# A change to a kernel

A Trainium2 kernel in raw Bass. Each change is traced through the code before it is run; then its result is given, and at the end why.

## The inputs

From the reference program:

~~~python
kernel_name = 'mk_sandwich_d1_jaxref_r4_401f01'
_drawn_inputs = setup_inputs
def setup_inputs(seed: int=0):
    np.random.seed(seed)
    _w = jnp.asarray
    def _L0_attn_setup():
        import jax, jax.numpy as jnp
        import numpy as np
        EMBED_DIM = 256
        NUM_HEADS = 16
        HEAD_DIM = EMBED_DIM // NUM_HEADS
        BATCH = 2
        SEQ = 512
        key = jax.random.key(seed)
        ks = jax.random.split(key, 9)
        f16 = jnp.float16
        def w(k):
            return (jax.random.normal(k, (EMBED_DIM, EMBED_DIM), dtype=jnp.float32) * 0.02).astype(f16)
        def b(k):
            return (jax.random.normal(k, (EMBED_DIM,), dtype=jnp.float32) * 0.02).astype(f16)
        hidden = (jax.random.normal(ks[0], (BATCH, SEQ, EMBED_DIM), dtype=jnp.float32) * 0.5).astype(f16)
        return {'hidden_states': hidden, 'wq': w(ks[1]), 'bq': b(ks[2]), 'wk': w(ks[3]), 'bk': b(ks[4]), 'wv': w(ks[5]), 'bv': b(ks[6]), 'wo': w(ks[7]), 'bo': b(ks[8])}
    _L0_attn_in = _L0_attn_setup()
    def _L0_ffn_setup():
        import jax, jax.numpy as jnp
        import numpy as np
        D, F, E, K = (256, 688, 8, 2)
        key = jax.random.key(seed)
        k0, k1, k2, k3, k4 = jax.random.split(key, 5)
        s = 0.02
        x = jax.random.normal(k0, (2, 128, D), jnp.float32)
        Ws = jax.random.normal(k1, (D, E), jnp.float32) * s
        bs = jnp.zeros((E,), jnp.float32)
        Wg = jax.random.normal(k2, (E, D, F), jnp.float32) * s
        Wu = jax.random.normal(k3, (E, D, F), jnp.float32) * s
        Wd = jax.random.normal(k4, (E, F, D), jnp.float32) * s
        return {'x': x, 'Ws': Ws, 'bs': bs, 'Wg': Wg, 'Wu': Wu, 'Wd': Wd}
    _L0_ffn_in = _L0_ffn_setup()
    _d = {'L0_attn_hidden_states': _L0_attn_in['hidden_states'], 'L0_attn_wq': _L0_attn_in['wq'], 'L0_attn_bq': _L0_attn_in['bq'], 'L0_attn_wk': _L0_attn_in['wk'], 'L0_attn_bk': _L0_attn_in['bk'], 'L0_attn_wv': _L0_attn_in['wv'], 'L0_attn_bv': _L0_attn_in['bv'], 'L0_attn_wo': _L0_attn_in['wo'], 'L0_attn_bo': _L0_attn_in['bo'], 'L0_ffn_Ws': _L0_ffn_in['Ws'], 'L0_ffn_bs': _L0_ffn_in['bs'], 'L0_ffn_Wg': _L0_ffn_in['Wg'], 'L0_ffn_Wu': _L0_ffn_in['Wu'], 'L0_ffn_Wd': _L0_ffn_in['Wd']}
    _x0 = _d['L0_attn_hidden_states']
    _d['L0_attn_hidden_states'] = jax.random.normal(jax.random.fold_in(jax.random.key(seed), 1), (8, 512, 256), dtype=_x0.dtype)
    del _x0
    return _d
def setup_inputs(seed=0):
    import zlib
    import numpy as np
    out = dict(_drawn_inputs(seed))
    spreads = {'L0_ffn_bs': (0.0, 0.1)}
    factors = {}
    for name, (base, spread) in spreads.items():
        noise = np.random.default_rng([zlib.crc32(name.encode()), seed]).standard_normal(out[name].shape)
        drawn = base * np.exp(spread * noise) if base else spread * noise
        out[name] = jnp.asarray(drawn.astype(out[name].dtype))
    for name, factor in factors.items():
        out[name] = (out[name] * factor).astype(out[name].dtype)
    return out
~~~

## The kernel

This version passes the check below. Parts that the changes do not touch are left out, as marked.

~~~python
from contextlib import ExitStack
import concourse.bass as bass
from concourse import mybir
ALU = mybir.AluOpType
ACT = mybir.ActivationFunctionType
AX = mybir.AxisListType
F32 = mybir.dt.float32
F16 = mybir.dt.float16
BF16 = mybir.dt.bfloat16
U32 = mybir.dt.uint32
P = 128
B, T, D = 8, 512, 256
H, HD = 16, 16
KD = D // P
QT = T // P
G, J = 4, 4
NT = B * QT
E, F = 8, 688
FC = -(-F // P)
FR = F - (FC - 1) * P
TILES_OF = ((0,), (1, 3), (2,))
FILLS = [(j, tiles) for tiles in TILES_OF for j in range(J)]
S_FILLS = [(j, tiles) for tiles in ((2, 0), (1,), (3,)) for j in range(J)]
CUTS = len(TILES_OF)
NF = len(FILLS)
def width(key_tiles):
    return sum(T - P * kt for kt in key_tiles)
P_COL = {(kt, j): sum(width(tiles) for _, tiles in FILLS[:i]) + width(tiles[:m])
         for i, (j, tiles) in enumerate(FILLS) for m, kt in enumerate(tiles)}
P_COLS = sum(width(tiles) for _, tiles in FILLS)
TOP = 2
# ... lines 32 to 39 left out
GU_LAST = 2 * GU_UP
GU = GU_LAST + P // 2 + FR
# ... lines 42 to 44 left out
WSCALE = 256.0
HSCALE = 64.0
MASK = -10000.0
INV_SCALE = float(HD) ** 0.5
def hold(eng, sem, value, spare):
    eng.wait_ge(sem, value)
    eng.sem_inc(spare, 1)
class Chain:
    def __init__(self, eng, sem, spare):
        self.eng, self.sem, self.spare, self.base, self.n = eng, sem, spare, 0, 0
    def link(self, ins):
        ins.then_inc(self.sem, 1)
        self.n += 1
        hold(self.eng, self.sem, self.base + self.n, self.spare)
# ... lines 59 to 61 left out
    def settle(self):
        hold(self.eng, self.sem, self.base + self.n, self.spare)
    def rebase(self, base):
        self.base, self.n = base, 0
def build(nc, x, wq, wk, wv, wo, bq, bk, bv, bo, ws, bs, wg, wu, wd, out):
# ... lines 67 to 70 left out
    with outer:
        def sb(stack, name, shape, dt):
            return stack.enter_context(nc.sbuf_tensor(name, shape, dt))
        def sem(name):
            return outer.enter_context(nc.semaphore(name))
        spare = sem("spare")
        bank = [outer.enter_context(nc.psum_tensor(f"bank{i}", [P, 512], F32)) for i in range(8)]
        keep = {
            "ident": sb(outer, "ident", [P, P], F16),
            "gu": [sb(outer, f"gu_part{i}", [P, E * KD * GU], F16) for i in range(2)],
            "wd": [sb(outer, f"wd_part{i}", [P, E * FC * D], F16) for i in range(2)],
            "slot": sb(outer, "slot", [P, QT, TOP], U32),
            "rows": sb(outer, "rows", [P, QT, TOP, W // 2], F32),
            "scattered": sem("scattered"),
            "fill": sb(outer, "fill", [P, E], F32),
            "first": sb(outer, "first", [P, E], F32),
        }
        attention(nc, sb, sem, spare, bank, keep, x, wq, wk, wv, wo, bq, bk, bv, bo, ws, bs, wg, wu, wd,
# ... lines 89 to 91 left out
        experts(nc, sb, sem, spare, bank, keep, x1_all, x1_in, x1_dram, xs_dram, ys_dram)
        combine(nc, sb, sem, spare, x1_all, x1_in, ys_dram, out)
    return nc
def scatter_rows(gp, keep, xs_dram, part, parts):
    n = TOP * QT
    for i in range(part * n // parts, (part + 1) * n // parts):
        t, r = i // TOP, i % TOP
        gp.indirect_dma_start(
            out=xs_dram[:, :], in_=keep["rows"][:, t, r, :], in_offset=None,
            out_offset=bass.IndirectOffsetOnAxis(ap=keep["slot"][:, t, r:r + 1], axis=0),
        ).then_inc(keep["scattered"], 16)
def attention(nc, sb, sem, spare, bank, keep, x, wq, wk, wv, wo, bq, bk, bv, bo, ws, bs, wg, wu, wd,
# ... lines 104 to 106 left out
    ident = keep["ident"]
    stack = ExitStack()
    with stack:
        wq_sb = sb(stack, "wq_sb", [P, KD, G, P], F16)
        wk_sb = sb(stack, "wk_sb", [P, KD, G, P], F16)
        wv_sb = sb(stack, "wv_sb", [P, KD, D], F16)
        wo_sb = sb(stack, "wo_sb", [P, KD, D], F16)
# ... lines 114 to 119 left out
        ws_f = sb(stack, "ws_f", [P, KD, E], F32)
        ws_r = sb(stack, "ws_r", [P, KD, E], F32)
        ws_part = sb(stack, "ws_part", [P, KD, 3, E], BF16)
        bs_sb = sb(stack, "bs_sb", [P, E], F32)
        mask = sb(stack, "mask", [P, T], F16)
# ... lines 125 to 131 stand in the diff
        xn = sb(stack, "xn", [P, QT, D], F16)
        xnT = sb(stack, "xnT", [P, KD, T], F16)
        qT = sb(stack, "qT", [P, G, T], F16)
        kT = sb(stack, "kT", [P, G, T], F16)
        va = sb(stack, "va", [P, G, QT, J, HD + 1], F16)
        v16 = sb(stack, "v16", [P, QT, J * HD], F16)
# ... lines 138 to 140 left out
        rden = sb(stack, "rden", [P, QT, J], F32)
        att = sb(stack, "att", [P, QT, D], F16)
        attT = sb(stack, "attT", [P, KD, T], F16)
        y = sb(stack, "y", [P, QT, D], F16)
        x1 = sb(stack, "x1", [P, QT, D], F16)
        stats = sb(stack, "stats", [P, QT, 6], F32)
        mv = sb(stack, "mv", [P, QT, 2], F16)
        veps = sb(stack, "veps", [P, QT], F16)
# ... lines 149 to 156 stand in the diff
        topf = sb(stack, "topf", [P, QT, TOP], F32)
        pick = [sb(stack, f"pick{r}", [P, QT, E], F32) for r in range(TOP)]
        both = sb(stack, "both", [P, QT, E], F16)
# ... lines 160 to 162 left out
        wts = sb(stack, "wts", [P, QT, TOP], F32)
        row = sb(stack, "row", [P, QT, E], F32)
        prow = [sb(stack, f"prow{r}", [P, QT, E], F32) for r in range(TOP)]
        slotf = sb(stack, "slotf", [P, QT, TOP], F32)
        rows16 = keep["rows"][:, :, :, :].bitcast(F16)
        slot, xn2 = keep["slot"], rows16[:, :, 0, 0:D]
        ids = sb(stack, "ids", [P, QT, TOP], F32)
# ... lines 170 to 174 left out
        OUT = PV_BANK[:, :].rearrange("p (t j c) -> p t j c", t=QT, j=J)
# ... lines 176 to 179 left out
        x_in = sem("x_in")
# ... lines 181 to 183 left out
        zero_ready = sem("zero_ready")
        bias_ready = sem("bias_ready")
        var_ready = sem("var_ready")
# ... lines 187 to 190 left out
        xn_ready = sem("xn_ready")
# ... lines 192 to 199 left out
        s_mm = sem("s_mm")
        s_max = sem("s_max")
        st_mm = sem("st_mm")
        p_ready = sem("p_ready")
# ... lines 204 to 209 left out
        x1_ready = sem("x1_ready")
# ... lines 211 to 215 left out
        logit_out = sem("logit_out")
# ... lines 217 to 221 left out
        slot_ready = sem("slot_ready")
        xn2_free = sem("xn2_free")
# ... lines 224 to 226 left out
        copy_ready = sem("copy_ready")
        zeros_out = sem("zeros_out")
        dve_chain = sem("dve_chain")
# ... lines 230 to 240 stand in the diff
        AT_FINISH = ((1, 4), (1, 6), (1, 7), (1, 8), (1, 9), (1, 10), (1, 10), (1, 11),
                     (2, 0), (2, 1), (2, 2), (2, 3), (2, 4), (2, 5), (2, 6), (2, 7), (2, 10), (2, 11))
# ... lines 243 to 255 stand in the diff
        def q_uses(grp, in_last):
            return 5 + 2 * grp if not in_last else 5 + 2 * LAST + (grp - LAST)
        with nc.Block() as block:
            @block.sync
# ... lines 260 to 287 stand in the diff
                                 (wo_sb[:, :, :], wo), (bq16[:, :], bq), (bk16[:, :], bk),
                                 (bv_sb[:, :], bv.partition_broadcast(P)),
                                 (bo_sb[:, :], bo.partition_broadcast(P)),
# ... lines 291 to 309 stand in the diff
                sp.wait_ge(zeros_out, 16)
            @block.gpsimd
            def _(pool):
                gp = nc.gpsimd
# ... lines 314 to 320 stand in the diff
                                base=TOP * B * T + E * TS, channel_multiplier=TS // P, **any_f))
                ch.link(gp.iota(ids[:, :, :], [[TOP * P, QT], [1, TOP]], base=0, channel_multiplier=TOP, **any_f))
                pool.sem_inc(ids_ready, 1)
                ch.link(gp.iota(iota8[:, :], [[1, E]], base=0, channel_multiplier=0,
                                allow_small_or_imprecise_dtypes=True))
                ch.link(gp.iota(keep["fill"][:, :], [[REGION, E]], base=0, channel_multiplier=0,
                                allow_small_or_imprecise_dtypes=True))
                ch.link(gp.iota(keep["first"][:, :], [[REGION, E]], base=0, channel_multiplier=0,
                                allow_small_or_imprecise_dtypes=True))
                for part in keep["gu"]:
                    ch.link(gp.memset(part[:, :].rearrange("p (r c) -> p r c", c=GU)[:, :, GU_LAST + FR:GU_LAST + P // 2],
                                      0.0))
                ch.link(gp.memset(ident[:, :], 0.0))
                ch.link(gp.affine_select(out=ident[:, :], in_=ident[:, :], compare_op=ALU.not_equal, fill=1.0,
                                         base=0, pattern=[[-1, P]], channel_multiplier=1))
                ch.link(gp.memset(before[:, :], 0.0))
                ch.link(gp.affine_select(out=before[:, :], in_=before[:, :], compare_op=ALU.is_ge, fill=1.0,
                                         base=0, pattern=[[-1, P]], channel_multiplier=1))
                ch.link(gp.memset(mask[:, :], 0.0))
                diagonal = mask[:, T - P:T]
                ch.link(gp.affine_select(out=diagonal, in_=diagonal, compare_op=ALU.is_ge,
                                         fill=MASK * INV_SCALE, base=0, pattern=[[-1, P]], channel_multiplier=1))
                for g in range(G):
                    last = gp.memset(va[:, g, :, :, HD:HD + 1], 1.0)
                    if g < G - 1:
# ... lines 346 to 369 stand in the diff
                    for kt in tiles:
                        at = P_COL[kt, 0] - P_COL[tiles[0], 0]
                        diagonal = banks[:, :, at:at + P]
# ... lines 373 to 418 stand in the diff
                pool.sem_inc(xn2_free, 1)
                rsqrt(3 * B - 1)
            @block.scalar
            def _(act):
                sc = nc.scalar
                act.wait_ge(w_in, 16 * 10)
                sc.activation(bq_sb[:, :], bq16[:, :], ACT.Copy).then_inc(bias_ready, 1)
                sc.activation(bk_sb[:, :], bk16[:, :], ACT.Copy).then_inc(bias_ready, 1)
                act.wait_ge(bias_ready, 2)
                m16 = M16.rearrange("p (k t) -> p k t", k=KD)
                def take_xnT(b):
                    act.wait_ge(xnT_mm, b + 1)
                    sc.activation(xnT[:, :, :], m16, ACT.Copy).then_inc(xnT_ready, 1)
                def take_q(use, g):
                    act.wait_ge(q_mm, use + 1)
                    sc.activation(qT[:, g, :], Q_BANK[:, :], ACT.Identity, bias=bq_sb[:, g:g + 1]).then_inc(q_out, 1)
                def take_k(grp, g):
                    act.wait_ge(k_mm, grp + 1)
                    sc.activation(kT[:, g, :], K_BANK[:, :], ACT.Identity, bias=bk_sb[:, g:g + 1]).then_inc(k_out, 1)
# ... lines 438 to 449 stand in the diff
                def take_xn2T(b):
                    act.wait_ge(xn2T_mm, b + 1)
                    sc.activation(attT[:, :, :], m16, ACT.Copy).then_inc(xn2T_out, 1)
                def copy_rows(b):
                    act.wait_ge(xn2_ready, b + 1)
                    sc.activation(rows16[:, :, 1, 0:D], xn2, ACT.Copy).then_inc(copy_ready, 1)
                def weight(b):
                    act.wait_ge(dif_ready, b + 1)
                    sc.activation(e1[:, :], dif[:, :], ACT.Exp).then_inc(e1_ready, 1)
                def batch(b, first, in_last):
                    for g in range(G):
                        grp = G * b + g
                        for i, (j, tiles) in enumerate(FILLS):
                            lo, hi = P_COL[tiles[0], j], P_COL[tiles[0], j] + width(tiles)
                            act.wait_ge(st_mm, NF * grp + i + 1)
                            act.wait_ge(pv_mm, NF * grp + i + 1)
                            sc.activation(pT[:, lo:hi], ST_BANK[i % 2][:, 0:hi - lo], ACT.Exp,
                                          scale=1.0 / INV_SCALE).then_inc(p_ready, 1)
                            if i == AT_MAXIMA + 1 and not (in_last and g == G - 1):
                                take_q_max(q_uses(grp, in_last), (g + 1) % G)
                            if i == 2 and g == 1 and not first:
                                take_attT(b - 1)
                            if i == AT_XN2_T + 1 and g == 3 and not first:
                                take_xn2T(b - 1)
                            if i == AT_XN2_T + 3 and g == 3 and not first:
                                copy_rows(b - 1)
                            if i == AT_NEXT_T + 1 and g == 0 and not in_last:
# ... lines 477 to 499 stand in the diff
                weight(B - 1)
            @block.vector
            def _(dve):
# ... lines 503 to 509 stand in the diff
                v.tensor_copy(spares.bitcast(U32)[:, :, :, D // 2], spare_ids[:, :, :]).then_inc(spare_ready, 1)
                v.memset(nmax[:, 0, :, :], 0.0).then_inc(p_ready, 2)
                v.memset(nmax[:, 1, :, :], 0.0).then_inc(pv_mm, NF)
                HALVES = (range(QT // 2), range(QT // 2, QT))
                def norm_stats(src, half):
                    for t in HALVES[half]:
                        last = v.bn_stats(stats[:, t, :], src[:, t, :])
                    if half:
                        ch.mark(last)
                def norm_moments(n):
# ... lines 520 to 522 left out
                    last.then_inc(var_ready, 1)
                def norm_centre(src, n, half):
                    if half == 0:
                        dve.wait_ge(var_ready, n + 1)
                    for t in HALVES[half]:
                        last = v.tensor_scalar(cen[:, t, :], src[:, t, :], mv[:, t, 0:1], None, ALU.subtract)
                    if half:
                        last.then_inc(cen_ready, 1)
                def norm_scale(dst, n, half):
# ... lines 532 to 534 left out
                    for t in HALVES[half]:
                        last = v.tensor_scalar(dst[:, t, :], cen[:, t, :], rstd[:, t:t + 1], None, ALU.mult)
                    return last
                def take_v(grp, g):
                    dve.wait_ge(v_mm, grp + 1)
                    v.tensor_copy(v16[:, :, :], M_BANK[:, 0:QT * J * HD].rearrange("p (t c) -> p t c", t=QT)
                                  ).then_inc(v16_ready, 1)
                    dve.wait_ge(v16_ready, grp + 1)
                    for t in range(QT):
                        last = v.tensor_tensor(va[:, g, t, :, 0:HD],
                                               v16[:, t, :].rearrange("p (j d) -> p j d", j=J),
                                               bv_sb[:, 64 * g:64 * (g + 1)].rearrange("p (j d) -> p j d", j=J), ALU.add)
                    last.then_inc(v_out, 1)
# ... lines 548 to 554 stand in the diff
                            out=unused[:, i % 2, at:at + n], in0=S_BANK[i % 2][:, at:at + n], in1=mask[:, T - n:T],
                            scale=-1.0, scalar=3.0e38, op0=ALU.add, op1=ALU.min,
                            accum_out=nmax[:, g % 2, qt, 32 * j + HD:32 * j + HD + 1])
                        at += n
                    last.then_inc(s_max, 1)
                def take_att(grp, g):
                    dve.wait_ge(pv_mm, NF * (grp + 2))
                    o = PV_BANK[:, :].rearrange("p (t j c) -> p t j c", t=QT, j=J)
                    ch.link(v.reciprocal(rden[:, :, :], o[:, :, :, HD]))
                    for t in range(QT):
                        last = v.tensor_tensor(att[:, t, 64 * g:64 * (g + 1)].rearrange("p (j d) -> p j d", j=J),
                                               o[:, t, :, 0:HD],
                                               rden[:, t, :].unsqueeze(2).broadcast_to([P, J, HD]), ALU.mult)
# ... lines 568 to 578 left out
                def add_x(b):
# ... lines 580 to 582 left out
                    v.tensor_tensor(x1[:, :, :], xr_sb[:, :, :], y[:, :, :], ALU.add).then_inc(x1_ready, 1)
                def finish(b, n, at):
# ... lines 585 to 602 left out
                    elif at in (11, 12):
                        if at == 11:
                            dve.wait_ge(x1_ready, b + 1)
# ... lines 606 to 610 left out
                    elif at in (16, 17):
                        if at == 16:
                            dve.wait_ge(xn2_free, b + 1)
# ... lines 614 to 616 left out
                def route(b, at):
                    if at == 0:
                        dve.wait_ge(logit_mm, b + 1)
# ... lines 620 to 626 stand in the diff
                    elif at == 2:
                        ch.settle()
                        v.tensor_tensor(dif[:, :], top[:, :, 1], top[:, :, 0], ALU.subtract).then_inc(dif_ready, 1)
# ... lines 630 to 632 left out
                    elif at == 3:
                        ch.settle()
                        ch.mark(v.tensor_copy(topf[:, :, :], topi[:, :, 0:TOP]))
                    elif at == 4:
                        ch.settle()
                        for r in range(TOP):
                            last = v.tensor_tensor(pick[r][:, :, :], iota8[:, :].unsqueeze(1).broadcast_to([P, QT, E]),
                                                   topf[:, :, r:r + 1].broadcast_to([P, QT, E]), ALU.is_equal)
# ... lines 641 to 645 left out
                def slots(b, at):
                    if at == 0:
                        dve.wait_ge(rank_mm, b + 1)
                        ch.mark(v.tensor_tensor(row[:, :, :], RANKS,
                                                keep["fill"][:, :].unsqueeze(1).broadcast_to([P, QT, E]), ALU.add))
                        dve.wait_ge(e1_ready, b + 1)
                        ch.mark(v.tensor_scalar(den[:, :], e1[:, :], 1.0, None, ALU.add))
                    elif at == 1:
                        ch.settle()
                        v.tensor_tensor(keep["fill"][:, :], keep["fill"][:, :], TOTAL, ALU.add).then_inc(rank_out, 1)
                        v.reciprocal(wts[:, :, 0], den[:, :])
                        for r in range(TOP):
                            last = v.tensor_tensor(prow[r][:, :, :], row[:, :, :], pick[r][:, :, :], ALU.mult)
                        ch.mark(last)
                    elif at == 2:
                        ch.settle()
                        v.tensor_tensor(wts[:, :, 1], e1[:, :], wts[:, :, 0], ALU.mult)
                        for r in range(TOP):
                            last = v.reduce_sum(slotf[:, :, r], prow[r][:, :, :], AX.X)
                        ch.mark(last)
                    elif at == 3:
# ... lines 667 to 669 left out
                        v.tensor_copy(keep["rows"][:, :, :, D // 2 + 1], wts[:, :, :]
                                      ).then_inc(slot_ready, 1)
                        ch.mark(v.tensor_scalar(ids[:, :, :], ids[:, :, :], float(TOP * T), None, ALU.add))
                def next_norm(b, n, at, first=False):
                    if at in (0, 1):
                        if at == 0:
                            dve.wait_ge(x_in, 16 * b + 16)
# ... lines 677 to 681 left out
                    elif at in (5, 6):
# ... lines 683 to 685 left out
                        if at == 6:
                            last.then_inc(xn_ready, 1)
                def batch(b, first, in_last):
                    for g in range(G):
                        grp = G * b + g
                        ahead = not (in_last and g >= 2)
                        if ahead:
                            dve.wait_ge(q_mm, 4 + 2 * grp)
                        for i in range(NF):
                            if ahead:
                                maxima(grp + 2, (g + 2) % G, i)
                            if i == AT_TAKE_ATT and not (first and g == 0):
                                if g == 1 and not first:
                                    dve.wait_ge(attT_mm, b)
                                take_att(grp - 1, (g - 1) % G)
                            for n, at in enumerate(AT_NEXT_NORM):
                                if at == (g, i) and not in_last:
                                    next_norm(b + 1, 1 if first else 3 * b - 1, n)
                            for n, at in enumerate(AT_FINISH):
                                if at == (g, i) and not first:
                                    finish(b - 1, 3 * b - (1 if in_last else 0), n)
                            for n, at in enumerate(AT_ROUTE):
                                if at == (g, i) and not first:
                                    route(b - 1, n)
                            for n, at in enumerate(AT_SLOTS):
                                if at == (g, i) and not first:
                                    slots(b - 1, n)
                        if not in_last:
                            take_v(grp + G, g)
# ... lines 715 to 721 left out
                dve.wait_ge(pv_mm, NF)
                for i in range(NF):
                    maxima(0, 0, i)
                take_v(G - 1, G - 1)
                for i in range(NF):
                    maxima(1, 1, i)
                for n in range(3):
                    src = ws_f if n == 0 else ws_r
# ... lines 730 to 743 stand in the diff
                for at in range(len(AT_ROUTE)):
                    route(B - 1, at)
                for at in range(len(AT_SLOTS)):
                    slots(B - 1, at)
            @block.tensor
            def _(pe):
                mm = nc.tensor.matmul
                def transpose4(src, signal):
                    for k in range(KD):
                        for t in range(QT):
                            last = nc.tensor.transpose(M16[:, T * k + P * t:T * k + P * (t + 1)],
                                                       src[:, t, P * k:P * (k + 1)], ident[:, :])
                    last.then_inc(signal, 1)
                def project_q(g):
                    for k in range(KD):
                        last = mm(Q_BANK[:, :], wq_sb[:, k, g, :], xnT[:, k, :], start=(k == 0), stop=(k == KD - 1))
                    last.then_inc(q_mm, 1)
                def project_k(g):
                    for k in range(KD):
                        last = mm(K_BANK[:, :], wk_sb[:, k, g, :], xnT[:, k, :], start=(k == 0), stop=(k == KD - 1))
                    last.then_inc(k_mm, 1)
                def project_v(g):
                    for t in range(QT):
                        for k in range(KD):
                            last = mm(M_BANK[:, 64 * t:64 * (t + 1)], xnT[:, k, P * t:P * (t + 1)],
                                      wv_sb[:, k, 64 * g:64 * (g + 1)], start=(k == 0), stop=(k == KD - 1))
                    last.then_inc(v_mm, 1)
                def scores_qk(g, i):
# ... lines 772 to 777 left out
                    last.then_inc(s_mm, 1)
# ... lines 779 to 792 left out
                def values(grp, g, i):
                    j, tiles = FILLS[i]
                    if j == 0:
                        pe.wait_ge(cut_ready, CUTS * grp + i // J + 1)
# ... lines 797 to 827 left out
                def batch(b, first, in_last):
                    for g in range(G):
                        grp = G * b + g
                        ahead = not (in_last and g >= 2)
                        pe.wait_ge(q_out, 4 + 2 * grp if not (in_last and g) else q_uses(grp, True))
                        if ahead:
                            pe.wait_ge(k_out, grp + 3)
                        for i in range(NF):
                            pe.wait_ge(p_ready, NF * grp + i + 1)
                            scores_kq(g, i)
                            if ahead:
                                pe.wait_ge(s_max, NF * (grp + 2) + i - 1)
# ... lines 840 to 862 left out
                            if i == AT_PROJECT_OUT and g == 1 and not first:
                                pe.wait_ge(q_out, q_uses(grp, in_last))
                                pe.wait_ge(k_out, grp + 4 if not in_last else G * B)
                                project_out(b - 1)
                            if i == AT_MAXIMA and not (in_last and g == G - 1):
                                if g == 1 and not first:
                                    pe.wait_ge(y_out, 2 * b - 1)
                                pe.wait_ge(s_max, NF * (grp + 2))
                                pe.wait_ge(q_out, q_uses(grp, in_last))
                                add_maxima((g + 1) % G)
                            if i == AT_NEXT_T and g == 0 and not in_last:
                                pe.wait_ge(xn_ready, b + 2)
# ... lines 875 to 887 left out
                        for i in range(NF - PV_LAG, NF):
                            values(grp, g, i)
                        if not in_last:
# ... lines 891 to 898 left out
                pe.wait_ge(xn_ready, 1)
# ... lines 900 to 912 left out
                def first_scores(grp):
                    pe.wait_ge(k_out, grp + 1)
                    for i in range(NF):
                        n = NF * grp + i
# ... lines 917 to 921 left out
                pe.wait_ge(q_out, G - 1)
                first_scores(0)
                pe.wait_ge(s_max, NF)
# ... lines 925 to 934 stand in the diff
                pe.wait_ge(xn2_ready, B)
                transpose4(xn2, xn2T_mm)
                pe.wait_ge(y_out, 2 * B)
                logits(B - 1)
                ranks(B - 1)
def experts(nc, sb, sem, spare, bank, keep, x1_all, x1_in, x1_dram, xs_dram, ys_dram):
# ... lines 941 to 945 left out
    CP = FC // 2
    M_MAX = B * T // TS
    ident, gu_part, wd_part = keep["ident"], keep["gu"], keep["wd"]
    stack = ExitStack()
    with stack:
# ... lines 951 to 956 left out
        count = sb(stack, "count", [P, E], F32)
# ... lines 958 to 971 left out
        xT = [sb(stack, f"xT{j}", [P, KD, TS], F16) for j in range(2)]
# ... lines 973 to 1007 left out
        with nc.Block() as block:
            @block.sync
            def _(sp):
# ... lines 1011 to 1020 left out
                sp.wait_ge(keep["scattered"], 16 * TOP * QT * B)
# ... lines 1022 to 1034 left out
            def _(pool):
                gp = nc.gpsimd
                any_f = dict(allow_small_or_imprecise_dtypes=True)
                gp.iota(iota_m[:, :], [[TS, M_MAX]], base=0, channel_multiplier=0, **any_f).then_inc(consts, 1)
                gp.iota(iota_i[:, :], [[1, NTILE]], base=0, channel_multiplier=0, **any_f).then_inc(consts, 1)
                gp.memset(one8[:, :], 1.0).then_inc(consts, 1)
# ... lines 1041 to 1058 left out
            def _(act):
                sc = nc.scalar
# ... lines 1061 to 1064 left out
                def tile(i, j, is_last):
                    def silu(n):
                        rows, c, cols, gate, _ = block_of(n)
# ... lines 1068 to 1070 left out
                    def high(n):
                        rows, c, cols, _, _ = block_of(n)
                        act.wait_ge(hid_ready, NB * i + n + 1)
                        act.wait_ge(down_mm, i + 1)
                        sc.activation(h1[rows, c, cols], hid[rows, c, cols], ACT.Copy).then_inc(h1_ready, 1)
# ... lines 1076 to 1091 left out
            def _(dve):
                v = nc.vector
                dve.sem_inc(y_ready, 1)
# ... lines 1095 to 1116 left out
                def tile(h, j, first):
# ... lines 1118 to 1123 left out
                    def hidden(n):
                        rows, c, cols, _, other = block_of(n)
                        dve.wait_ge(silu_ready, NB * i + n + 1)
                        v.scalar_tensor_tensor(hid[rows, c, cols], other, HSCALE / WSCALE, act_g[rows, c, cols],
                                               ALU.mult, ALU.mult).then_inc(hid_ready, 1)
                    def low(n):
                        rows, c, cols, _, _ = block_of(n)
# ... lines 1131 to 1154 left out
            def _(pe):
# ... lines 1156 to 1163 left out
                def up(i, j, c, col):
                    last = None
                    for half in range(2):
# ... lines 1167 to 1175 left out
                        for dst, at, width in sources:
                            for s in range(2 * KD):
                                k, part = s // 2, s % 2
# ... lines 1179 to 1214 left out
                pe.sem_inc(down_mm, 1)
# ... lines 1216 to 1225 left out
def combine(nc, sb, sem, spare, x1_all, x1_in, ys_dram, out):
# ... lines 1227 to 1231 left out
    stack = ExitStack()
    with stack:
# ... lines 1234 to 1247 left out
        var_ready = sem("var_ready3")
# ... lines 1249 to 1253 left out
        with nc.Block() as block:
            @block.sync
            def _(sp):
# ... lines 1257 to 1261 left out
                for j in range(2):
                    sp.sem_inc(stored[j], 16)
# ... lines 1264 to 1275 left out
            def _(pool):
                gp = nc.gpsimd
                gp.memset(eps[:, :], LN_EPS).then_inc(eps_ready, 1)
                pool.sem_inc(fin, 2)
# ... lines 1280 to 1288 left out
            def _(act):
                act.wait_ge(eps_ready, 1)
                def root(h, r):
                    act.wait_ge(var_ready, RING * h + r + 1)
# ... lines 1293 to 1311 left out
            def _(dve):
                v = nc.vector
                ch = Chain(dve, cchain, spare)
                def step(h, r, first=False, early=False, last=False):
# ... lines 1316 to 1334 left out
                    if not last:
                        for t in range(TT):
                            done = v.bn_aggr(mv[r][:, t, :], stats[r][:, t, :])
                        done.then_inc(var_ready, 1)
                    if not first:
                        v.scalar_tensor_tensor(shift[before][:, :], mv[before][:, :, 0], -1.0, rstd[before][:, :],
                                               ALU.mult, ALU.mult).then_inc(shift_ready, 1)
                dve.sem_inc(cchain, 1)
# ... lines 1343 to 1383 left out
~~~

## The check

Each version is built for the chip and then run in the instruction-level simulator with its race detector on. The run must end, and the outputs must be finite and agree with the reference within bounds. A version can fail by a data race, a semaphore race, a deadlock, NaN or inf, wrong values, a read of memory that it has not written, or a refusal by the build. The simulator fills memory that was never written with NaN and refuses most reads of bytes that still belong to an earlier tile.

## Change 1, to the kernel above

~~~diff
--- before.py
+++ after.py
@@ -125,7 +125,6 @@
         before = sb(stack, "before", [P, P], F16)
         ones = sb(stack, "ones", [P, P], F16)
         power = sb(stack, "power", [P, 2, QT], F32)
-        wscale = sb(stack, "wscale", [P, 1], F32)
         iota8 = sb(stack, "iota8", [P, E], F32)
         x_sb = sb(stack, "x_sb", [P, QT, D], F16)
         xr_sb = sb(stack, "xr_sb", [P, QT, D], F16)
@@ -149,8 +148,7 @@
         std = sb(stack, "std", [P, QT], F16)
         cen = sb(stack, "cen", [P, QT, D], F16)
         rstd = sb(stack, "rstd", [P, QT], F32)
-        st_gu = sb(stack, "st_gu", [P, KD * F], F32)
-        st_d = sb(stack, "st_d", [P, FC * D], F32)
+        stage = [sb(stack, f"stage{j}", [P, FC * D], F32) for j in range(2)]
         logit = sb(stack, "logit", [P, QT, E], F32)
         top = sb(stack, "top", [P, QT, E], F32)
         topi = sb(stack, "topi", [P, QT, E], U32)
@@ -230,11 +228,9 @@
         ws_chain = sem("ws_chain")
         v16_ready = sem("v16_ready")
         y16_ready = sem("y16_ready")
-        g_in = sem("g_in")
-        d_in = sem("d_in")
-        u_in = sem("u_in")
+        piece_in = [sem(f"piece_in{j}") for j in range(2)]
         hi_ready = sem("hi_ready")
-        mul_ready = sem("mul_ready")
+        scaled_ready = sem("scaled_ready")
         lo_ready = sem("lo_ready")
         AT_TAKE_ATT, AT_MAXIMA, AT_PROJECT_OUT, AT_NEXT_T, AT_XN2_T, AT_RANKS = 4, 6, 4, 9, 0, 9
         AT_NEXT_NORM = ((0, 0), (0, 1), (0, 2), (0, 3), (0, 4), (0, 6), (0, 7))
@@ -243,13 +239,24 @@
         AT_ROUTE = ((3, 4), (3, 5), (3, 6), (3, 6), (3, 7), (3, 8))
         AT_SLOTS = ((3, 9), (3, 10), (3, 11), (3, 11))
         AT_SCATTER = ((1, 0), (1, 1))
-        STEPS = 17
         LAST = G * (B - 1)
-        def places(b, which, part):
+        PIECES = 3 * E
+        EARLY = 6
+        PIECES_AT = {(b, g): tuple(range(EARLY + 2 * (G * b + g), min(EARLY + 2 * (G * b + g) + 2, PIECES)))
+                     for b in range(B) for g in range(G)}
+        def stage_of(n):
+            which = n % 3
             if which == 1:
-                return ((keep["wd"][part][:, bass.ds(b * (FC * D), FC * D)], st_d[:, :]),)
-            dst = keep["gu"][part][:, bass.ds(b * (KD * GU), KD * GU)].rearrange("p (k c) -> p k c", k=KD)
-            src = st_gu[:, :].rearrange("p (k f) -> p k f", k=KD)
+                return stage[n % 2][:, :]
+            return stage[n % 2][:, 0:KD * F]
+        def landed(n):
+            return sum(16 * (2 if m % 3 == 1 else 1) for m in range(n % 2, n + 1, 2))
+        def places(n, part):
+            e, which = n // 3, n % 3
+            if which == 1:
+                return ((keep["wd"][part][:, e * (FC * D):(e + 1) * (FC * D)], stage_of(n)),)
+            dst = keep["gu"][part][:, e * (KD * GU):(e + 1) * (KD * GU)].rearrange("p (k c) -> p k c", k=KD)
+            src = stage_of(n).rearrange("p (k f) -> p k f", k=KD)
             at, last_at = (0, GU_LAST) if which == 0 else (GU_UP, GU_LAST + P // 2)
             return ((dst[:, :, at:at + GU_UP], src[:, :, 0:GU_UP]),
                     (dst[:, :, last_at:last_at + FR], src[:, :, GU_UP:F]))
@@ -260,28 +267,32 @@
             def _(sp):
                 def load_x(dst, b, signal):
                     sp.dma_start(dst[:, :, :], x_v[b, :, :, :]).then_inc(signal, 16)
-                def load_gu(src, e, signal):
-                    sp.dma_start(st_gu[:, :].rearrange("p (k f) -> p k f", k=KD),
-                                 src[e, :, :].rearrange("(k p) f -> p k f", p=P)).then_inc(signal, 16)
-                def load_d(e):
-                    sp.dma_start(st_d[:, 0:(FC - 1) * D].rearrange("p (c d) -> p c d", c=FC - 1),
-                                 wd[e, 0:(FC - 1) * P, :].rearrange("(c p) d -> p c d", p=P)).then_inc(d_in, 16)
-                    sp.dma_start(st_d[0:FR, (FC - 1) * D:FC * D], wd[e, (FC - 1) * P:F, :]).then_inc(d_in, 16)
-                def batch(b, first, in_last, more_x):
-                    hold(sp, lo_ready, 3 * b + 1, spare)
-                    load_gu(wu, b, u_in)
-                    if not first:
-                        hold(sp, x1_ready, b, spare)
+                def load_piece(n):
+                    e, which, signal = n // 3, n % 3, piece_in[n % 2]
+                    if n >= 2:
+                        sp.wait_ge(lo_ready, n - 1)
+                    if which == 1:
+                        st = stage[n % 2]
+                        sp.dma_start(st[:, 0:(FC - 1) * D].rearrange("p (c d) -> p c d", c=FC - 1),
+                                     wd[e, 0:(FC - 1) * P, :].rearrange("(c p) d -> p c d", p=P)).then_inc(signal, 16)
+                        sp.dma_start(st[0:FR, (FC - 1) * D:FC * D], wd[e, (FC - 1) * P:F, :]).then_inc(signal, 16)
+                    else:
+                        sp.dma_start(stage_of(n).rearrange("p (k f) -> p k f", k=KD),
+                                     (wg, None, wu)[which][e, :, :].rearrange("(k p) f -> p k f", p=P)
+                                     ).then_inc(signal, 16)
+                def batch(b):
+                    first_piece = PIECES_AT[b, 0][0] + 2 if PIECES_AT[b, 0] else PIECES
+                    if b:
+                        sp.wait_ge(x1_ready, b)
                         sp.dma_start(x1_v[b - 1, :, :, :], x1[:, :, :]).then_inc(x1_out, 16)
                     load_x(xr_sb, b, xr_in)
-                    if not in_last:
-                        hold(sp, xn_ready, b + 2, spare)
-                        if more_x:
-                            load_x(x_sb, b + 2, x_in)
-                        hold(sp, lo_ready, 3 * b + 2, spare)
-                        load_d(b + 1)
-                        hold(sp, lo_ready, 3 * b + 3, spare)
-                        load_gu(wg, b + 1, g_in)
+                    for n in range(first_piece, min(first_piece + 2, PIECES)):
+                        load_piece(n)
+                    if b < B - 2:
+                        sp.wait_ge(xn_ready, b + 2)
+                        load_x(x_sb, b + 2, x_in)
+                    for n in range(first_piece + 2, min(first_piece + 8, PIECES)):
+                        load_piece(n)
                 sp.sem_inc(x1_out, 16)
                 load_x(x_sb, 0, x_in)
                 for dst, src in ((wq_sb[:, :, :, :], wq), (wk_sb[:, :, :, :], wk), (wv_sb[:, :, :], wv),
@@ -291,19 +302,18 @@
                                  (ws_f[:, :, :], ws.rearrange("(k p) e -> p k e", p=P)),
                                  (bs_sb[:, :], bs.partition_broadcast(P))):
                     sp.dma_start(dst, src).then_inc(w_in, 16)
-                load_gu(wg, 0, g_in)
+                load_piece(0)
                 sp.wait_ge(zero_ready, 1)
-                load_d(0)
+                load_piece(1)
                 sp.wait_ge(xn_ready, 1)
                 load_x(x_sb, 1, x_in)
                 sp.wait_ge(spare_ready, 1)
                 sp.dma_start(xs_dram[E * REGION:, :].rearrange("(e p t) w -> p e (t w)", p=P, t=TS // P),
                              spares.bitcast(F32).rearrange("p e t w -> p e (t w)")).then_inc(zeros_out, 16)
-                batch(0, True, False, True)
-                with sp.Fori(1, B - 2) as b:
-                    batch(b, False, False, True)
-                batch(B - 2, False, False, False)
-                batch(B - 1, False, True, False)
+                for n in range(2, EARLY + 2):
+                    load_piece(n)
+                for b in range(B):
+                    batch(b)
                 sp.wait_ge(x1_ready, B)
                 sp.dma_start(x1_v[B - 1, :, :, :], x1[:, :, :]).then_inc(x1_out, 16)
                 sp.wait_ge(x1_out, 16 * B + 16)
@@ -314,7 +324,6 @@
                 ch = Chain(pool, pool_const, spare)
                 ch.link(gp.memset(power[:, 0, :], 0.5))
                 ch.link(gp.memset(power[:, 1, :], -1.0))
-                ch.link(gp.memset(wscale[:, :], WSCALE))
                 ch.link(gp.memset(ones[:, :], 1.0))
                 any_f = dict(allow_small_or_imprecise_dtypes=True)
                 ch.link(gp.iota(spare_ids[:, :, :], [[TS, SPARE_TILES + 1], [1, TS // P]],
@@ -346,24 +355,19 @@
                         ch.link(last)
                 last.then_inc(const_ready, 1)
                 def rsqrt(n):
-                    hold(pool, var_ready, n + 1, spare)
+                    pool.wait_ge(var_ready, n + 1)
                     gp.tensor_scalar(veps[:, :], mv[:, :, 1], LN_EPS16, None, ALU.add).then_inc(veps_ready, 1)
                     pool.wait_ge(veps_ready, n + 1)
                     gp.tensor_tensor(std[:, :], veps[:, :], power[:, 0, :], ALU.pow).then_inc(std_ready, 1)
                     pool.wait_ge(std_ready, n + 1)
                     gp.tensor_tensor(rstd[:, :], std[:, :], power[:, 1, :], ALU.pow).then_inc(rstd_ready, 1)
-                def scale_stage(b, which):
-                    stage, n, count = (st_gu, st_d, st_gu)[which], (KD * F, FC * D, KD * F)[which], 3 * b + which
-                    pool.wait_ge(hi_ready, count + 1)
-                    gp.tensor_tensor(stage[:, :], stage[:, :], wscale[:, 0:1].broadcast_to([P, n]),
-                                     ALU.mult).then_inc(mul_ready, 1)
-                def rest(b, which):
-                    hold(pool, mul_ready, 3 * b + which + 1, spare)
-                    for (dst, src), (high, _) in zip(places(b, which, 1), places(b, which, 0)):
+                def low_part(n):
+                    pool.wait_ge(scaled_ready, n + 1)
+                    for (dst, src), (high, _) in zip(places(n, 1), places(n, 0)):
                         last = gp.tensor_tensor(dst, src, high, ALU.subtract)
                     last.then_inc(lo_ready, 1)
                 def cut(grp, c):
-                    hold(pool, p_ready, NF * grp + J * (c + 1) + 2, spare)
+                    pool.wait_ge(p_ready, NF * grp + J * (c + 1) + 2)
                     tiles = TILES_OF[c]
                     at = P_COL[tiles[0], 0]
                     banks = pT[:, at:at + J * width(tiles)].rearrange("p (j n) -> p j n", j=J)
@@ -373,46 +377,36 @@
                         last = gp.affine_select(out=diagonal, in_=diagonal, compare_op=ALU.is_ge, fill=0.0, base=0,
                                                 pattern=[[0, J], [1, P]], channel_multiplier=-1)
                     last.then_inc(cut_ready, 1)
-                def batch(b, first, in_last, scattering):
+                def batch(b):
+                    first, in_last, scattering = b == 0, b == B - 1, b >= 2
                     for g in range(G):
                         for c in range(CUTS):
                             cut(G * b + g, c)
                             at = (g, c)
+                            if c < len(PIECES_AT[b, g]):
+                                low_part(PIECES_AT[b, g][c])
                             if at == (0, 0) and not in_last:
                                 rsqrt(1 if first else 3 * b - 1)
-                            if at == (0, 1):
-                                scale_stage(b, 0)
-                            if at == (0, 2):
-                                rest(b, 0)
                             if at == (1, 0) and scattering:
-                                hold(pool, slot_ready, b - 1, spare)
-                                hold(pool, copy_ready, b - 1, spare)
+                                pool.wait_ge(slot_ready, b - 1)
+                                pool.wait_ge(copy_ready, b - 1)
                             if at in AT_SCATTER and scattering:
                                 scatter_rows(gp, keep, xs_dram, AT_SCATTER.index(at), len(AT_SCATTER))
                             if at == (1, 2) and not first:
                                 rsqrt(3 * b - (1 if in_last else 0))
-                            if at == (2, 0):
-                                if scattering:
-                                    pool.wait_ge(keep["scattered"], 16 * TOP * QT * (b - 1))
-                                    pool.sem_inc(xn2_free, 1)
-                                scale_stage(b, 1)
+                            if at == (2, 0) and scattering:
+                                pool.wait_ge(keep["scattered"], 16 * TOP * QT * (b - 1))
+                                pool.sem_inc(xn2_free, 1)
                             if at == (2, 1) and not first:
                                 rsqrt(3 * b + 1 - (1 if in_last else 0))
-                            if at == (2, 2):
-                                rest(b, 1)
-                            if at == (3, 0):
-                                scale_stage(b, 2)
-                            if at == (3, 1):
-                                rest(b, 2)
                 pool.sem_inc(xn2_free, 1)
                 rsqrt(0)
-                batch(0, True, False, False)
-                batch(1, False, False, False)
-                with pool.Fori(2, B - 1) as b:
-                    batch(b, False, False, True)
-                batch(B - 1, False, True, True)
-                hold(pool, slot_ready, B - 1, spare)
-                hold(pool, copy_ready, B - 1, spare)
+                for n in range(EARLY):
+                    low_part(n)
+                for b in range(B):
+                    batch(b)
+                pool.wait_ge(slot_ready, B - 1)
+                pool.wait_ge(copy_ready, B - 1)
                 scatter_rows(gp, keep, xs_dram, 0, 1)
                 rsqrt(3 * B - 2)
                 pool.wait_ge(keep["scattered"], 16 * TOP * QT * (B - 1))
@@ -438,12 +432,14 @@
                 def take_q_max(use, g):
                     act.wait_ge(q_mm, use + 1)
                     sc.activation(qT[:, g, :], Q_BANK[:, :], ACT.Copy).then_inc(q_out, 1)
-                def part(b, which):
-                    signal, amount = ((g_in, 16), (d_in, 32), (u_in, 16))[which]
-                    act.wait_ge(signal, amount * b + amount)
-                    for dst, src in places(b, which, 0):
+                def high_part(n):
+                    act.wait_ge(piece_in[n % 2], landed(n))
+                    for dst, src in places(n, 0):
                         last = sc.activation(dst, src, ACT.Copy, scale=WSCALE)
                     last.then_inc(hi_ready, 1)
+                def scale_stage(n):
+                    act.wait_ge(hi_ready, n + 1)
+                    sc.activation(stage_of(n), stage_of(n), ACT.Copy, scale=WSCALE).then_inc(scaled_ready, 1)
                 def take_attT(b):
                     act.wait_ge(attT_mm, b + 1)
                     sc.activation(attT[:, :, :], m16, ACT.Copy).then_inc(attT_out, 1)
@@ -477,23 +473,29 @@
                                 take_xnT(b + 1)
                             if i == 7 and g == 3 and not first:
                                 weight(b - 1)
-                            if i == 4 and g < 3:
-                                part(b, g)
+                            if i in (3, 7) and i // 4 < len(PIECES_AT[b, g]):
+                                high_part(PIECES_AT[b, g][i // 4])
+                            if i in (4, 8) and i // 4 <= len(PIECES_AT[b, g]):
+                                scale_stage(PIECES_AT[b, g][i // 4 - 1])
                         if not in_last:
                             take_q(q_uses(grp, False) + 1, g)
                             take_k(grp + G, g)
                 take_xnT(0)
-                act.wait_ge(zeros_out, 16)
                 for g in range(G - 1):
                     take_q(g, g)
                     take_k(g, g)
+                for n in range(EARLY // 2):
+                    high_part(n)
+                    scale_stage(n)
                 take_q_max(3, 0)
                 take_q(4, G - 1)
                 take_k(G - 1, G - 1)
-                batch(0, True, False)
-                with act.Fori(1, B - 1) as b:
-                    batch(b, False, False)
-                batch(B - 1, False, True)
+                for n in range(EARLY // 2, EARLY):
+                    high_part(n)
+                    scale_stage(n)
+                act.wait_ge(zeros_out, 16)
+                for b in range(B):
+                    batch(b, b == 0, b == B - 1)
                 take_attT(B - 1)
                 take_xn2T(B - 1)
                 copy_rows(B - 1)
@@ -503,7 +505,8 @@
                 v = nc.vector
                 ch = Chain(dve, dve_chain, spare)
                 wch = Chain(dve, ws_chain, spare)
-                v.memset(st_d[:, (FC - 1) * D:FC * D], 0.0).then_inc(zero_ready, 1)
+                v.memset(stage[0][:, KD * F:FC * D], 0.0)
+                v.memset(stage[1][:, (FC - 1) * D:FC * D], 0.0).then_inc(zero_ready, 1)
                 v.memset(spares, 0.0).then_inc(zero_ready, 1)
                 dve.wait_ge(zero_ready, 2)
                 dve.wait_ge(ids_ready, 1)
@@ -548,7 +551,7 @@
                 def maxima(grp, g, i):
                     j, tiles = S_FILLS[i]
                     at = 0
-                    hold(dve, s_mm, NF * grp + i + 1, spare)
+                    dve.wait_ge(s_mm, NF * grp + i + 1)
                     for qt in tiles:
                         n = P * (qt + 1)
                         last = v.tensor_tensor_reduce(
@@ -620,7 +623,7 @@
                         v.tensor_tensor(logit[:, :, :], LOGITS, bs_sb[:, :].unsqueeze(1).broadcast_to([P, QT, E]),
                                         ALU.add).then_inc(logit_out, 1)
                     elif at == 1:
-                        hold(dve, logit_out, b + 1, spare)
+                        dve.wait_ge(logit_out, b + 1)
                         for t in range(QT):
                             last = v.max(top[:, t, :], logit[:, t, :])
                         ch.mark(last)
@@ -730,14 +733,8 @@
                     wch.link(v.tensor_copy(ws_part[:, :, n, :], src[:, :, :]))
                     if n < 2:
                         wch.link(v.tensor_tensor(ws_r[:, :, :], src[:, :, :], ws_part[:, :, n, :], ALU.subtract))
-                batch(0, True, False)
-                start = ch.n
-                with dve.Fori(1, B - 1) as b:
-                    ch.rebase(start + STEPS * (b - 1))
-                    batch(b, False, False)
-                    assert ch.n == STEPS, ch.n
-                ch.rebase(start + STEPS * (B - 2))
-                batch(B - 1, False, True)
+                for b in range(B):
+                    batch(b, b == 0, b == B - 1)
                 take_att(G * B - 1, G - 1)
                 for at in range(len(AT_FINISH)):
                     finish(B - 1, 3 * B - 2, at)
@@ -925,10 +922,8 @@
                 add_maxima(0)
                 first_projections(G - 1, G)
                 first_scores(1)
-                batch(0, True, False)
-                with pe.Fori(1, B - 1) as b:
-                    batch(b, False, False)
-                batch(B - 1, False, True)
+                for b in range(B):
+                    batch(b, b == 0, b == B - 1)
                 pe.wait_ge(att_out, G * B)
                 transpose4(att, attT_mm)
                 project_out(B - 1)
~~~

### Trace

1. Hunks in order.
- `wscale` is removed. `st_gu`/`st_d` become `stage[0]`/`stage[1]`, each [128, 1536] F32.
- `g_in`/`d_in`/`u_in` become `piece_in[0..1]`; `mul_ready` becomes `scaled_ready`.
- `STEPS` goes; `PIECES`, `EARLY`, `PIECES_AT`, `stage_of`, `landed` and a new `places` arrive.
- Sync: `load_piece(n)` and an unrolled `batch(b)` with a new load order.
- Pool: `scale_stage`/`rest` become `low_part`, after cuts 0 and 1 of a group. Holds become plain waits.
- ACT: `high_part` at i=3 and 7, `scale_stage` at i=4 and 8. The `zeros_out` wait moves to just before the batches.
- DVE: two memsets on `stage`; holds become waits; loops unrolled. PE: loops unrolled.

2. Sizes. FC = 6, FR = 48, FC*D = 1536, KD*F = 1376. The old stages take 5504 + 6144 bytes per partition, the new ones 12288. Growth is 640 bytes less the small `wscale`; the total cannot be formed from the printed lines.

3. Piece numbering. PIECES = 24 and EARLY = 6.
- (0,0)=6,7; (0,1)=8,9; (0,2)=10,11; (0,3)=12,13.
- (1,0)=14,15; (1,1)=16,17; (1,2)=18,19; (1,3)=20,21; (2,0)=22,23. Later entries are empty.
- The ACT indices `i // 4` at 3, 7 and `i // 4 - 1` at 4, 8 give 0 and 1 each time. Each piece is therefore converted, scaled and subtracted once.

4. Semaphore counts. `landed(0)`=16, `landed(1)`=32, `landed(2)`=32, `landed(4)`=16+16+32=64. Could a DMA of piece n+2 fill the count for piece n on the shared `piece_in`? `load_piece(n)` waits `lo_ready` ≥ n-1, so `low_part(n-2)` has finished, and that needed piece n-2 fully landed. One piece per semaphore is in flight, which closes this.

5. Stage contents. Does a wd piece read unwritten bytes? Piece 1 in `stage[1]` has rows 48..127 of columns 1280..1535 zeroed, and sync waits `zero_ready` 1 first. Piece 4 in `stage[0]` has columns 1376..1535 zeroed. Rows 48..127 of columns 1280..1375 hold piece 2's scaled wu. These are finite: about 0.02 × 256, then × 256 in `high_part`, near 1300, below the fp16 limit even for several sigma. Gate and up pieces refresh those columns before each later wd piece, so the factor does not compound. Whether the down matmul uses rows past 47 is in omitted lines.

6. The unsignalled first memset. `v.memset(stage[0][:, KD*F:FC*D], 0.0)` carries no increment, but the next DVE memset signals. The Trainium skill's PSUM page calls the VectorE queue strict FIFO. Piece 4's DMA, the first overlapping access, comes far later, after `lo_ready` 3. No fault is established.

7. The `zeros_out` move. `spares` is defined in omitted lines, so whether `qT`, `kT` or `keep` bytes share its memory cannot be told. Nothing rests on it here.

8. Start-up. Sync issues load 0, passes `zero_ready`, issues load 1, passes `xn_ready` 1 and `spare_ready`, then loads 2..7. ACT does pieces 0..2 after its first three q and k copies, and 3..5 after the fourth. Pool runs `rsqrt(0)`, then `low_part(0..5)`. Load 2 needs `lo_ready` 1, which needs `scaled_ready` 1, which needs piece 0. The chain advances without a circle; load 7 needs only `low_part(5)`.

9. Batch 0 on sync: `first_piece` = 6+2 = 8. It loads 8 and 9, waits `xn_ready` 2 (DVE's next norm at (0,7)), then loads 10..15. Load 15 needs `low_part(13)` in group (0,3). ACT needs 8 at (0,1), 14 at (1,0). All come in time.

10. Batch 1 on sync: `first_piece` = 16. Before any load stands `sp.wait_ge(x1_ready, b)` with b=1. Piece 16 is therefore issued only after DVE has added x1 of batch 0. The old code issued `load_gu(wu, b, u_in)` before that hold, and wd of the batch was loaded in the previous one, so no weight needed in groups 0..2 stood behind `x1_ready` of the same batch.

11. Who needs piece 16? ACT in batch 1, g=1 (grp 5), i=3: the exp, then `high_part(16)`, which waits `piece_in[0]`. ACT is in order, so exp i=4 of group 5 cannot run until sync passes `x1_ready` 1.

12. Can `x1_ready` 1 come with ACT stopped there? It is incremented in `add_x(0)`, called from `finish(0, ...)`, whose first step is at (1,4), next at (1,6), then up to (2,11). `p_ready` stands at 2 + 60 + 4 = 66. PE iteration i waits `NF * grp + i + 1` = 61 + i, so it runs i = 0..5 and stops at i=6, needing 67. The `s_max` wait `NF * (grp + 2) + i - 1` shows that the score for maximum i is produced in iteration i. DVE's `maxima(7, 3, 6)` then waits `s_mm` 91 for ever, before finish step 1 at (1,6). Only finish step 0 at (1,4) can run.

13. Could step 0 alone signal `x1_ready`? The step bodies are omitted, but printed waits constrain them. Pool runs two norms for each finish: `rsqrt(3 * b)` at (1,2) and `rsqrt(3 * b + 1)` at (2,1). Step 11 waits `x1_ready` to begin the second norm, and steps 16, 17 write xn2. The first norm, numbered n = 3b = 3, thus belongs to steps before 11, on y ahead of the add. Its rsqrt follows `cut(5, 2)`, which waits `p_ready` 60 + 12 + 2 = 74: all twelve exps of group 5. ACT has done four.

14. The circle: ACT `high_part(16)` → sync load 16 → `x1_ready` 1 → DVE finish of batch 0 → PE iteration 6 and Pool `cut(5, 2)` → ACT exp i=4. No timing breaks it, since every wait is on a count only the next member gives.

15. Remaining places. The dropped holds leave waits with the same values. `scale_stage` in place follows `hi_ready` n+1, so the ACT read precedes the ACT write. Unrolled DVE chain counts run on without rebase, consistent with `base + n`.

16. Weighing: the circle is certain on every schedule and is met in batch 1, before any output exists. The unseen alias of `spares` is only a possibility. The forecast is a hang, with ACT waiting for piece 16 and sync waiting for `x1_ready`.

Verdict before the run: it deadlocks (chance of passing: 4 in 100).

### Result

The version deadlocked.

~~~text
DeadlockException: Deadlock detected!
simulate(): machine quiescent with 36 timeline(s) still parked — deadlock:
  core 0 I-108: parked on SemWait { wait: SyncWait { sync_type: semaphore, id: 133, ant_name: Some("x1_ready"), wait_mode: sem_ge_imm, wait_value: Some(1), wait_reg: None }, receive_overhead_ns: 0 }
  core 0 I-1188: parked on SemWait { wait: SyncWait { sync_type: semaphore, id: 156, ant_name: Some("piece_in0"), wait_mode: sem_ge_imm, wait_value: Some(192), wait_reg: None }, receive_overhead_ns: 8 }
  core 0 I-2822: parked on SemWait { wait: SyncWait { sync_type: semaphore, id: 123, ant_name: Some("s_mm"), wait_mode: sem_ge_imm, wait_value: Some(91), wait_reg: None }, receive_overhead_ns: 7 }
[cut]
~~~

## Trying a fix

Steps 10 to 14 found it: `x1_ready` at 1 parks sync, and `piece_in0` at 192 is `landed(16)`, twelve increments of 16. A repair can issue group 5's pieces before that wait; 18 and 19 need only `low_part(16)` and `low_part(17)`, so four go first.

~~~diff
--- before.py
+++ after.py
@@ -283,14 +283,14 @@
                 def batch(b):
                     first_piece = PIECES_AT[b, 0][0] + 2 if PIECES_AT[b, 0] else PIECES
+                    for n in range(first_piece, min(first_piece + 4, PIECES)):
+                        load_piece(n)
                     if b:
                         sp.wait_ge(x1_ready, b)
                         sp.dma_start(x1_v[b - 1, :, :, :], x1[:, :, :]).then_inc(x1_out, 16)
                     load_x(xr_sb, b, xr_in)
-                    for n in range(first_piece, min(first_piece + 2, PIECES)):
-                        load_piece(n)
                     if b < B - 2:
                         sp.wait_ge(xn_ready, b + 2)
                         load_x(x_sb, b + 2, x_in)
-                    for n in range(first_piece + 2, min(first_piece + 8, PIECES)):
+                    for n in range(first_piece + 4, min(first_piece + 8, PIECES)):
                         load_piece(n)
                 sp.sem_inc(x1_out, 16)
~~~

Pieces 16 to 19 wait only for `low_part(14)` to `low_part(17)`, which precede `cut(5, 2)` on Pool, so groups 5 and 6 can finish and `x1_ready` 1 can come. Pieces 20 to 23 then arrive for groups 7 and 8. Order on each stage and all counts stay. The `xr_sb` load still follows `x1_ready`. The moved `zeros_out` wait and the stale padding rows remain unproved risks in lines left out, but a pass is likely. Chance of passing: 83 in 100.

The patched version passed the check.

The pass confirms that issuing 16 to 19 ahead of `x1_ready` breaks the circle; it was not run on a chip. The cure keeps the two-buffer staging and the unrolled loops. It gives up some early issue: in batch 0 the `xr_sb` load now stands behind load 11, which waits for `lo_ready` 10. The run does not show that 18 and 19 also had to move. The `x1_ready` wait still stands ahead of loads 20 to 23, but ACT first needs piece 20 in group 7, and DVE's step 11 of `finish` already needs `x1_ready` at (2, 3), in group 6.

## Why change 1 failed

Each queue's waits run in the order of its code, and the Trainium skill calls the ScalarE queue strict FIFO, so a late load holds up all later exps. Before the change `load_gu(wu, b, u_in)` stood ahead of the `x1_ready` hold, and the batch's other two weights were loaded in the previous batch. A chip would hang too, by the same waits (not run).

The trace in hindsight. The forecast of a hang was right. Step 11 decided it, with step 12's count; the message bears out both.
One false step: step 15, "The dropped holds leave waits with the same values". The sync holds on `lo_ready` changed: wd of expert b+1 went from 3b+2 to 3b+3 (`n - 1` with n = 3b+4), and wg from 3b+3 to 3b+2. This does not touch the circle.
Steps 12 and 13 rest partly on left-out lines: the body of `finish` and where scores are issued. The parked `s_mm` wait bears out the PE stall. The doubt in step 7 about `spares` was not settled by the message; the patched version keeps the moved `zeros_out` wait and passed the simulator.

To carry over. When loads on one in-order queue are regrouped behind a wait on a later result, check for each load whether its consumer must run before that result can be signalled.
